# A change to a kernel

A Trainium2 kernel in raw Bass. Each change is traced through the code before it is run; then its result is given, and at the end why.

## The inputs

From the reference program:

~~~python
kernel_name = 'mk_xattn_seq_d2_seqx_r4_508bf0'
~~~

The reference program's inputs, by name, type and shape:

~~~text
x: float32 [2, 512, 256]
ctx_1024: float32 [2, 1024, 256]
L0_xattn_sa_wq: float32 [256, 256]
L0_xattn_sa_bq: float32 [256]
L0_xattn_sa_wk: float32 [256, 256]
L0_xattn_sa_bk: float32 [256]
L0_xattn_sa_wv: float32 [256, 256]
L0_xattn_sa_bv: float32 [256]
L0_xattn_sa_wo: float32 [256, 256]
L0_xattn_sa_bo: float32 [256]
L0_xattn_ca_wq: float32 [256, 256]
L0_xattn_ca_bq: float32 [256]
L0_xattn_ca_wk: float32 [256, 256]
L0_xattn_ca_bk: float32 [256]
L0_xattn_ca_wv: float32 [256, 256]
L0_xattn_ca_bv: float32 [256]
L0_xattn_ca_wo: float32 [256, 256]
L0_xattn_ca_bo: float32 [256]
L0_xattn_ln1_g: float32 [256]
L0_xattn_ln1_b: float32 [256]
L0_xattn_ln2_g: float32 [256]
L0_xattn_ln2_b: float32 [256]
L0_xattn_ln3_g: float32 [256]
L0_xattn_ln3_b: float32 [256]
L0_xattn_router_w: float32 [256, 8]
L0_xattn_router_b: float32 [8]
L0_xattn_e_w1: float32 [8, 256, 1024]
L0_xattn_e_b1: float32 [8, 1024]
L0_xattn_e_w2: float32 [8, 1024, 256]
L0_xattn_e_b2: float32 [8, 256]
L1_xattn_sa_wq: float32 [256, 256]
L1_xattn_sa_wk: float32 [256, 256]
L1_xattn_sa_wv: float32 [256, 256]
L1_xattn_sa_wo: float32 [256, 256]
L1_xattn_samlp_wg: float32 [256, 1024]
L1_xattn_samlp_wu: float32 [256, 1024]
L1_xattn_samlp_wd: float32 [1024, 256]
L1_xattn_ca_wq: float32 [256, 256]
L1_xattn_ca_wk: float32 [256, 256]
L1_xattn_ca_wv: float32 [256, 256]
L1_xattn_ca_wo: float32 [256, 256]
L1_xattn_camlp_wg: float32 [256, 1024]
L1_xattn_camlp_wu: float32 [256, 1024]
L1_xattn_camlp_wd: float32 [1024, 256]
~~~

## The kernel

This version passes the check below. Parts that the changes do not touch are left out, as marked.

~~~python
from contextlib import ExitStack
import numpy as np
from concourse import mybir
F32 = mybir.dt.float32
BF16 = mybir.dt.bfloat16
U32 = mybir.dt.uint32
ALU = mybir.AluOpType
ACT = mybir.ActivationFunctionType
AX = mybir.AxisListType
P = 128
B, S, D = 2, 512, 256
SE = 1024
T = B * S
DC = D // P
TB = S // P
NT = T // P
FF = 1024
FC = FF // P
E = 8
NEG = -1.0e30
EPS = 1e-5
class Signal:
    def __init__(self, sem, known):
        self.sem, self.known, self.count, self.seen = sem, known, 0, {}
    def next(self, label=None, by=1):
        self.count += by
        if label is not None:
            self.seen[label] = self.count
        return self.sem, by
    def when(self, label):
        return self.sem, (self.known[label] if self.known is not None else 1)
    def now(self):
        return self.sem, self.count
class Attention:
    def __init__(self, name, heads, nk, causal, group, split_rows, layer, lead):
        self.name, self.H, self.nk, self.causal, self.G = name, heads, nk, causal, group
        self.HD = D // heads
        self.scale = 1.0 / float(np.sqrt(self.HD))
        self.KT = nk // P
        self.layer = layer
        self.groups = [(b, g) for b in range(B) for g in range(heads // group)]
        self.heads = {(b, g): [g * group + j for j in range(group)] for b, g in self.groups}
        self.lead = lead
    def queries_from(self, kt):
        return kt * P if self.causal else 0
    def keys_to(self, qt):
        return (qt + 1) * P if self.causal else self.nk
# ... lines 48 to 57 left out
        out, at, held = [], 0, []
# ... lines 59 to 80 left out
ATTENTIONS = {
# ... lines 82 to 86 left out
QUERY_PARTS = (0, 0, 1, 1, 0, 2)
KEY_PARTS = (0, 1, 0, 1, 2, 0)
def program(nc, io, known):
    ctx = ExitStack()
    signals = {}
    with ctx:
        def sb(name, shape, dt=F32):
            return ctx.enter_context(nc.sbuf_tensor(name, shape, dt))
        def signal(name):
            s = Signal(ctx.enter_context(nc.semaphore(name)), None if known is None else known[name])
            signals[name] = s
            return s
        ident = sb("ident", [P, P])
# ... lines 100 to 102 left out
        onesb = sb("onesb", [P, P], BF16)
        onesf = sb("onesf", [P, 32])
        minus_half = sb("minus_half", [P, TB])
        expert_no = sb("expert_no", [P, E])
        xT = sb("xT", [P, DC, T])
        xtok = sb("xtok", [P, NT, D])
# ... lines 109 to 111 left out
        vx = sb("vx", [P, 16 * 272 + 16])
# ... lines 113 to 132 left out
        rb = sb("rb", [P, E])
        b1T = sb("b1T", [P, E, FC])
        b2 = sb("b2", [E, D])
        lg = sb("lg", [P, NT, E])
        best = sb("best", [P, NT, 8])
        besti = sb("besti", [P, NT, 8], U32)
        bestf = sb("bestf", [P, NT, 8])
        small = sb("small", [P, 6, NT])
        comb = sb("comb", [P, NT, E])
        comb2 = sb("comb2", [P, NT, E])
        combT = otok[0:E, :, :].rearrange("e t d -> e (t d)")
        a_bank = [ctx.enter_context(nc.psum_tensor(f"a_bank{i}", [P, 2 * 512], F32)) for i in range(2)]
        b_bank = [ctx.enter_context(nc.psum_tensor(f"b_bank{i}", [P, 512], F32)) for i in range(2)]
        o_bank = [ctx.enter_context(nc.psum_tensor(f"o_bank{i}", [P, 512], F32)) for i in range(2)]
        arena_f = arena[:, :].bitcast(F32)
        ctx_in = arena_f[:, 0:16 * D].rearrange("p (t d) -> p t d", t=16)
        w1 = [arena_f[:, 2048 * i:2048 * (i + 1)].rearrange("p (c f) -> p c f", c=DC) for i in range(2)]
        w2 = [arena_f[:, 4096 + 2048 * i:4096 + 2048 * (i + 1)].rearrange("p (c n) -> p c n", c=FC)
              for i in range(2)]
        hT = [arena_f[:, 8192 + 4096 * i:8192 + 4096 * (i + 1)].rearrange("p (c t) -> p c t", c=FC)
              for i in range(2)]
        mlp_w = [arena_f[:, 16384 + 2048 * i:16384 + 2048 * (i + 1)] for i in range(3)]
        gate = arena_f[:, 22528:22528 + 1024].rearrange("p (i t) -> p i t", i=2)
        def q_stack(a, b, i=0):
            n = a.H * S
            base = (b * 3 + i) * n if a.layer else b * n
            return arena[:, base:base + n].rearrange("p (h t) -> p h t", h=a.H)
# ... lines 160 to 163 left out
        def m_rows(b):
            return arena[:, 28672 + b * 2048:28672 + (b + 1) * 2048].rearrange("p (h t) -> p h t", h=4)
        def v_head(a, tile, h):
            if a.layer:
                return vx[:, tile * D + h * 64:tile * D + h * 64 + 64]
            return vx[:, tile * 272 + h * 17:tile * 272 + h * 17 + 32]
        scratch_q = nc.dram_tensor("scratch_q", (4, 3, D, T), BF16, kind="Internal").ap()
        scratch_k = nc.dram_tensor("scratch_k", (4, 3, D, B * SE), BF16, kind="Internal").ap()
        a_full = signal("a_full")
        b_full = signal("b_full")
        pv_done = signal("pv_done")
        pe_past = signal("pe_past")
        a_free = signal("a_free")
        vec = signal("vec")
        b_free = signal("b_free")
        act_done = signal("act_done")
        pool_done = signal("pool_done")
        load = {n: signal("load_" + n) for n in
                ("x", "ctx", "wsa0", "wca0", "wsa1", "wca1", "rows", "mlp_sa1", "mlp_ca1")}
        w_load = [signal(f"load_w{i}") for i in range(2)]
        part_out = [signal(f"part_out{i}") for i in range(2)]
        stack_in = [signal(f"stack_in{i}") for i in range(4)]
        shift_in = [signal(f"shift_in{i}") for i in range(2)]
        stored = signal("stored")
        att_index = {n: i for i, n in enumerate(ATTENTIONS)}
        split_jobs = []
        for n, a in ATTENTIONS.items():
            split_jobs += [(n, "k", u) for u in range(B * a.nk // S)]
# ... lines 192 to 195 left out
        b_turn = {} if known is None else known["_b_turn"]
        def a_slot(key):
            return a_bank[a_turn.get(key, 0)]
        def b_slot(key):
            return b_bank[b_turn.get(key, 0)]
        block = ctx.enter_context(nc.Block())
        @block.tensor
        def _(pe):
            def take_a(key):
                if len(a_keys) >= 2:
                    pe.wait_ge(*a_free.when(a_keys[-2]))
                a_keys.append(key)
                return a_bank[(len(a_keys) - 1) % 2]
            def take_b(key):
                if len(b_keys) >= 2:
                    pe.wait_ge(*b_free.when(b_keys[-2]))
                b_keys.append(key)
                return b_bank[(len(b_keys) - 1) % 2]
            def turn(key, tiles):
                pair = take_a(key)
                for t, tile in enumerate(tiles):
                    for c in range(DC):
                        mm = pe.transpose(pair[:, c * S + t * P:c * S + (t + 1) * P],
                                          tile[:, c * P:(c + 1) * P], ident[:, :])
                mm.then_inc(*a_full.next(key))
# ... lines 221 to 370 left out
            def attend(name):
                a = ATTENTIONS[name]
                pe.wait_ge(*load["w" + name].when("all"))
                projections(a, wset[att_index[name] % 2])
                attention(a)
                pe.wait_ge(*a_free.when(a_keys[-1]))
# ... lines 377 to 380 left out
            pair = take_a(key)
            pe.wait_ge(*load["rows"].when("all"))
            for t in range(NT):
                for c in range(DC):
                    mm = pe.matmul(pair[:, t * E:(t + 1) * E], xT[:, c, t * P:(t + 1) * P], rw[:, c, :],
                                   start=(c == 0), stop=(c == DC - 1))
            mm.then_inc(*a_full.next(key))
            def expert_hidden(e, hf):
                if hf == 0:
                    pe.wait_ge(*w_load[e % 2].when(e))
                for f in range(FC):
                    bank = take_b(("h", e, hf, f))
                    for c in range(DC):
                        mm = pe.matmul(bank[:, :], w1[e % 2][:, c, f * P:(f + 1) * P],
                                       xT[:, c, hf * S:(hf + 1) * S], start=(c == 0), stop=(c == DC - 1))
                    mm.then_inc(*b_full.next(("h", e, hf, f)))
            def expert_out(e, hf):
                pair = take_a(("eo", e, hf))
                pe.wait_ge(*b_free.when(("h", e, hf, FC - 1)))
                for t in range(TB):
                    for f in range(FC):
                        mm = pe.matmul(pair[:, t * D:(t + 1) * D], hT[hf][:, f, t * P:(t + 1) * P],
                                       w2[e % 2][:, f, :], start=(f == 0), stop=(f == FC - 1))
                mm.then_inc(*a_full.next(("eo", e, hf)))
            expert_hidden(0, 0)
            pair = take_a(("combT",))
            pe.wait_ge(*vec.when("comb"))
            for t in range(NT):
                mm = pe.transpose(pair[0:E, t * P:(t + 1) * P], comb[:, t, :], ident[:, :])
# ... lines 410 to 415 left out
                    mm = pe.matmul(pair[:, t * D:(t + 1) * D], combT[:, at:at + P], b2[:, :],
                                   start=True, stop=True)
                mm.then_inc(*a_full.next(("b2", b)))
            order = [(e, hf) for e in range(E) for hf in range(B)]
            for i, (e, hf) in enumerate(order):
                if i + 1 < len(order):
                    expert_hidden(*order[i + 1])
                expert_out(e, hf)
            for b in range(B):
                pe.wait_ge(*pool_done.when(("ln", "moe", b)))
                turn(("turn", b, "moe"), [xtok[:, b * TB + t, :] for t in range(TB)])
            pe.wait_ge(*a_free.when(a_keys[-1]))
            def mlp(name):
                wg = mlp_w[0].rearrange("p (c f) -> p c f", c=DC)
                wu = mlp_w[1].rearrange("p (c f) -> p c f", c=DC)
                wd = mlp_w[2].rearrange("p (c n) -> p c n", c=FC)
                pe.wait_ge(*load["mlp_" + name].when("all"))
                for hf in range(B):
                    for f in range(FC):
                        bank = take_b(("g", name, hf, f))
                        for c in range(DC):
                            mm = pe.matmul(bank[:, :], wg[:, c, f * P:(f + 1) * P], xT[:, c, hf * S:(hf + 1) * S],
                                           start=(c == 0), stop=(c == DC - 1))
                        mm.then_inc(*b_full.next(("g", name, hf, f)))
                        pair = take_a(("u", name, hf, f))
                        for c in range(DC):
                            mm = pe.matmul(pair[:, 0:S], wu[:, c, f * P:(f + 1) * P], xT[:, c, hf * S:(hf + 1) * S],
                                           start=(c == 0), stop=(c == DC - 1))
                        mm.then_inc(*a_full.next(("u", name, hf, f)))
                for hf in range(B):
                    pair = take_a(("down", name, hf))
                    pe.wait_ge(*a_free.when(("u", name, hf, FC - 1)))
                    for dc in range(DC):
                        for f in range(FC):
                            mm = pe.matmul(pair[:, dc * S:(dc + 1) * S], wd[:, f, dc * P:(dc + 1) * P],
                                           hT[hf][:, f, :], start=(f == 0), stop=(f == FC - 1))
                    mm.then_inc(*a_full.next(("down", name, hf)))
                pe.wait_ge(*a_free.when(a_keys[-1]))
# ... lines 454 to 466 left out
        def _(dve):
            def copy_T(key, dst):
                dve.wait_ge(*a_full.when(key))
                dve.tensor_copy(dst, a_slot(key)[:, :].rearrange("p (c t) -> p c t", c=DC))\
                   .then_inc(*a_free.next(key))
# ... lines 472 to 517 left out
            def normalise_rows(b, name):
                for t in range(TB):
                    dve.bn_stats(stats[:, t, :], xtok[:, b * TB + t, :]).then_inc(*vec.next())
                dve.wait_ge(*vec.now())
                for t in range(TB):
                    dve.bn_aggr(mv[:, t, :], stats[:, t, :]).then_inc(*vec.next())
                dve.wait_ge(*vec.now())
                dve.tensor_scalar(var[:, :], mv[:, :, 1], EPS, None, ALU.add)\
                   .then_inc(*vec.next(("var", name, b)))
                dve.wait_ge(*pool_done.when(("rstd", name, b)))
                for t in range(TB):
                    x = xtok[:, b * TB + t, :]
                    dve.tensor_scalar(x, x, mv[:, t, 0:1], rstd[:, t:t + 1], ALU.subtract, ALU.mult)\
                       .then_inc(*vec.next(("centred", name, b)))
# ... lines 532 to 619 left out
            for u in range(B * SE // S):
                copy_T(("ctx", u), ctxT[:, :, u * S:(u + 1) * S])
            dve.wait_ge(*load["rows"].when("all"))
            for name in ("sa0", "ca0"):
                projections(name)
                attention(ATTENTIONS[name])
            def link(ins):
                ins.then_inc(*vec.next())
                dve.wait_ge(*vec.now())
            key = ("router",)
            dve.wait_ge(*a_full.when(key))
            dve.tensor_tensor(lg[:, :, :], a_slot(key)[:, 0:NT * E].rearrange("p (t e) -> p t e", e=E),
                              rb[:, :].unsqueeze(1).to_broadcast([P, NT, E]), ALU.add)\
               .then_inc(*a_free.next(key))
            dve.wait_ge(*a_free.now())
            link(dve.tensor_reduce(small[:, 0, :], lg[:, :, :], AX.X, ALU.max))
            dve.tensor_tensor(lg[:, :, :], lg[:, :, :], small[:, 0, :].unsqueeze(2).to_broadcast([P, NT, E]),
                              ALU.subtract).then_inc(*vec.next("logits"))
            dve.wait_ge(*act_done.when("router_exp"))
# ... lines 639 to 642 left out
            for t in range(NT):
                dve.max(best[:, t, :], lg[:, t, :]).then_inc(*vec.next())
            dve.wait_ge(*vec.now())
            dve.tensor_tensor(small[:, 3, :], best[:, :, 1], best[:, :, 0], ALU.subtract)\
               .then_inc(*vec.next("gap"))
            for t in range(NT):
                dve.max_index(besti[:, t, :], best[:, t, :], lg[:, t, :]).then_inc(*vec.next())
            dve.wait_ge(*vec.now())
            link(dve.tensor_copy(bestf[:, :, :], besti[:, :, :]))
            dve.wait_ge(*act_done.when("gap_exp"))
            link(dve.tensor_scalar(small[:, 4, :], small[:, 3, :], 1.0, None, ALU.add))
            link(dve.reciprocal(small[:, 4, :], small[:, 4, :]))
            link(dve.tensor_tensor(small[:, 5, :], small[:, 3, :], small[:, 4, :], ALU.mult))
            for t in range(NT):
                dve.tensor_scalar(comb[:, t, :], expert_no[:, :], bestf[:, t, 0:1], small[:, 4, t:t + 1],
                                  ALU.is_equal, ALU.mult).then_inc(*vec.next())
                dve.tensor_scalar(comb2[:, t, :], expert_no[:, :], bestf[:, t, 1:2], small[:, 5, t:t + 1],
                                  ALU.is_equal, ALU.mult).then_inc(*vec.next())
            dve.wait_ge(*vec.now())
            dve.tensor_tensor(comb[:, :, :], comb[:, :, :], comb2[:, :, :], ALU.add).then_inc(*vec.next("comb"))
            dve.wait_ge(*a_full.when(("combT",)))
            dve.tensor_copy(combT[:, :], a_slot(("combT",))[0:E, :]).then_inc(*a_free.next(("combT",)))
            for b in range(B):
                key = ("b2", b)
                dve.wait_ge(*a_full.when(key))
                x = xtok[:, b * TB:(b + 1) * TB, :]
                dve.tensor_tensor(x, a_slot(key)[:, :].rearrange("p (t d) -> p t d", t=TB), x, ALU.add)\
                   .then_inc(*a_free.next(key))
            dve.wait_ge(*a_free.now())
            for e in range(E):
                for hf in range(B):
                    key = ("eo", e, hf)
                    dve.wait_ge(*a_full.when(key))
                    if e:
                        dve.wait_ge(*a_free.when(("eo", e - 1, hf)))
                    for t in range(TB):
                        x = xtok[:, hf * TB + t, :]
                        ins = dve.scalar_tensor_tensor(out=x, in0=a_slot(key)[:, t * D:(t + 1) * D],
                                                       scalar=comb[:, hf * TB + t, e:e + 1], in1=x,
                                                       op0=ALU.mult, op1=ALU.add)
                        ins.then_inc(*(a_free.next(key) if t == TB - 1 else vec.next()))
            dve.wait_ge(*a_free.now())
            for b in range(B):
                normalise_rows(b, "moe")
                if b == 0:
                    continue
            for b in range(B):
                copy_T(("turn", b, "moe"), xT[:, :, b * S:(b + 1) * S])
            def mlp(name):
                for hf in range(B):
                    for f in range(FC):
                        key = ("u", name, hf, f)
                        dve.wait_ge(*a_full.when(key))
                        dve.wait_ge(*b_free.when(("g", name, hf, f)))
                        dve.tensor_tensor(hT[hf][:, f, :], a_slot(key)[:, 0:S], gate[:, f % 2, :], ALU.mult)\
                           .then_inc(*a_free.next(key))
                for hf in range(B):
                    key = ("down", name, hf)
                    dve.wait_ge(*a_full.when(key))
                    x = xT[:, :, hf * S:(hf + 1) * S]
                    dve.tensor_tensor(x, a_slot(key)[:, :].rearrange("p (c t) -> p c t", c=DC), x, ALU.add)\
                       .then_inc(*a_free.next(key))
                dve.wait_ge(*a_free.now())
            for name in ("sa1", "ca1"):
                projections(name)
# ... lines 708 to 717 left out
        def _(act):
            def exps(a):
                for step in a.steps():
# ... lines 721 to 724 left out
                    w = S - a.queries_from(kt)
                    act.wait_ge(*b_full.when(key))
                    if n >= 4:
                        act.wait_ge(*pv_done.when((a.name, n - 4)))
                    act.activation(probs[:, n % 4, 0:w], b_slot(key)[:, 0:w], ACT.Exp, scale=a.scale)\
                       .then_inc(*b_free.next(key))
            exps(ATTENTIONS["sa0"])
            exps(ATTENTIONS["ca0"])
            act.wait_ge(*vec.when("logits"))
            act.activation(lg[:, :, :], lg[:, :, :], ACT.Exp).then_inc(*act_done.next("router_exp"))
            act.wait_ge(*vec.when("gap"))
            act.activation(small[:, 3, :], small[:, 3, :], ACT.Exp).then_inc(*act_done.next("gap_exp"))
            for e in range(E):
                for hf in range(B):
                    for f in range(FC):
                        key = ("h", e, hf, f)
                        act.wait_ge(*b_full.when(key))
                        if f == 0 and e:
                            act.wait_ge(*a_full.when(("eo", e - 1, hf)))
                        act.activation(hT[hf][:, f, :], b_slot(key)[:, :], ACT.Gelu, bias=b1T[:, e, f:f + 1])\
                           .then_inc(*b_free.next(key))
            def silus(name):
                for hf in range(B):
                    for f in range(FC):
                        key = ("g", name, hf, f)
                        act.wait_ge(*b_full.when(key))
                        n = hf * FC + f
                        if n >= 2:
                            act.wait_ge(*a_free.when(("u", name, (n - 2) // FC, (n - 2) % FC)))
                        act.activation(gate[:, f % 2, :], b_slot(key)[:, :], ACT.Silu).then_inc(*b_free.next(key))
            exps(ATTENTIONS["sa1"])
            silus("sa1")
# ... lines 757 to 759 left out
        def _(pool):
            for t, v in ((ident, 0.0), (identb, 0.0), (mask_q, 0.0), (mask_k, 0.0)):
                pool.memset(t[:, :], v).then_inc(*pool_done.next())
            pool.memset(onesb[:, :], 1.0).then_inc(*pool_done.next())
            pool.memset(onesf[:, :], 1.0).then_inc(*pool_done.next())
            pool.memset(minus_half[:, :], -0.5).then_inc(*pool_done.next())
            pool.iota(expert_no[:, :], pattern=[[1, E]], base=0, channel_multiplier=0,
                      allow_small_or_imprecise_dtypes=True).then_inc(*pool_done.next())
            pool.wait_ge(*pool_done.now())
            for m in (ident, identb):
                pool.affine_select(out=m[:, :], in_=m[:, :], compare_op=ALU.not_equal, fill=1.0, base=0,
                                   pattern=[[-1, P]], channel_multiplier=1).then_inc(*pool_done.next())
            pool.affine_select(out=mask_q[:, :], in_=mask_q[:, :], compare_op=ALU.is_ge, fill=NEG, base=0,
                               pattern=[[-1, P]], channel_multiplier=1).then_inc(*pool_done.next())
            pool.affine_select(out=mask_k[:, :], in_=mask_k[:, :], compare_op=ALU.is_ge, fill=NEG, base=0,
                               pattern=[[1, P]], channel_multiplier=-1).then_inc(*pool_done.next())
            pool.memset(vx[:, :], 1.0).then_inc(*pool_done.next("constants"))
            pool.wait_ge(*a_full.when(("ctx", B * SE // S - 1)))
            pool.memset(arena[96:99, 16384:49152], 1.0).then_inc(*pool_done.next("shift_ones"))
            def add_bo(name):
                if name == "sa0":
                    pool.wait_ge(*load["rows"].when("all"))
                    pool.wait_ge(*a_full.when(("x", B - 1)))
                else:
                    pool.wait_ge(*a_full.when(("turn", B - 1, "sa0")))
                pool.wait_ge(*pool_done.now())
                r = row[name[:2] + "_bo"][:, :].unsqueeze(1).to_broadcast([P, NT, D])
                pool.tensor_tensor(xtok[:, :, :], xtok[:, :, :], r, ALU.add).then_inc(*pool_done.next(("bo", name)))
            def layernorm(name, ln, b):
                pool.wait_ge(*vec.when(("var", name, b)))
                pool.tensor_tensor(rstd[:, :], var[:, :], minus_half[:, :], ALU.pow)\
                    .then_inc(*pool_done.next(("rstd", name, b)))
                pool.wait_ge(*vec.when(("centred", name, b)))
                x = xtok[:, b * TB:(b + 1) * TB, :]
                pool.tensor_tensor(x, x, row[ln + "_g"][:, :].unsqueeze(1).to_broadcast([P, TB, D]), ALU.mult)\
                    .then_inc(*pool_done.next())
                pool.wait_ge(*pool_done.now())
                pool.tensor_tensor(x, x, row[ln + "_b"][:, :].unsqueeze(1).to_broadcast([P, TB, D]), ALU.add)\
                    .then_inc(*pool_done.next(("ln", name, b)))
            for name, ln in (("sa0", "ln1"), ("ca0", "ln2")):
                add_bo(name)
                for b in range(B):
                    layernorm(name, ln, b)
            for b in range(B):
                layernorm("moe", "ln3", b)
            for b in range(B):
                pool.wait_ge(*a_full.when(("eo", E - 1, B - 1)))
                pool.memset(m_rows(b), 0.0).then_inc(*pool_done.next(("m_zero", "sa1")))
            pool.wait_ge(*a_full.when(("down", "sa1", B - 1)))
            for b in range(B):
                pool.memset(m_rows(b), 0.0).then_inc(*pool_done.next(("m_zero", "ca1")))
        @block.sync
        def _(sp):
            def loads(name, pairs):
                for dst, src in pairs:
                    sp.dma_start(dst, src).then_inc(*load[name].next("all", 16))
            def weights(name):
                pre = "L%s_xattn_%s_w" % (name[2], name[:2])
                i = att_index[name]
                return [(wset[i % 2][:, n], io[pre + c].rearrange("(c p) n -> p c n", p=P))
                        for n, c in enumerate("qkvo")]
# ... lines 821 to 831 left out
                     (b2[:, :], io[L0 + "e_b2"]),
                     (rw[:, :, :], io[L0 + "router_w"].rearrange("(c p) n -> p c n", p=P))])
            loads("wca0", weights("ca0"))
            def stack(name):
                a = ATTENTIONS[name]
                ai = att_index[name]
                jobs = [j for j in split_jobs if j[0] == name]
                if name == "ca0":
                    sp.wait_ge(*a_free.when(("heads", B - 1, "sa0")))
                if name == "ca1":
                    sp.wait_ge(*a_full.when(("down", "sa1", B - 1)))
                for _, which, u in jobs:
                    i = split_no[name, which, u]
                    scr = (scratch_q if which == "q" else scratch_k)[ai]
                    sp.wait_ge(*vec.when(("split", i)))
                    for c in range(DC):
                        sp.dma_start(scr[:, c * P:(c + 1) * P, u * S:(u + 1) * S].rearrange("r p t -> p r t"),
                                     parts[:, i % 2, c]).then_inc(*part_out[i % 2].next(i, 16))
                    sp.wait_ge(*part_out[i % 2].now())
                    per = a.nk // S if which == "k" else 1
                    b, t0 = u // per, (u % per) * S
                    if name == "sa0" and i == 0:
                        sp.wait_ge(*a_full.when(("ctx", B * SE // S - 1)))
                    if name == "sa1":
                        sp.wait_ge(*a_full.when(("eo", E - 1, B - 1)))
                    order = QUERY_PARTS if which == "q" else KEY_PARTS
                    for r, part in enumerate(order):
                        src = scr[part, :, u * S:(u + 1) * S].rearrange("(h d) t -> d h t", d=a.HD)
                        if a.layer == 0:
                            st = (q_stack if which == "q" else k_stack)(a, b)
                            dst = st[r * 16:(r + 1) * 16, :, t0:t0 + S]
                        elif which == "q":
                            dst = q_stack(a, b, r // 2)[(r % 2) * 64:(r % 2) * 64 + 64, :, t0:t0 + S]
                        else:
                            if r in (2, 3):
                                continue
                            dst = k_stack(a, b, 0 if r < 2 else 1)[(r % 2) * 64:(r % 2) * 64 + 64, :, t0:t0 + S]
                        sp.dma_start(dst, src).then_inc(*stack_in[ai].next("all", 16))
            def shifts(name):
                a = ATTENTIONS[name]
                for gi, (b, g) in enumerate(a.groups):
                    sp.wait_ge(*vec.when(("shift", name, gi)))
                    if gi == 0:
                        sp.wait_ge(*pool_done.when(("m_zero", name) if a.layer else "shift_ones"))
                    for r in range(3):
                        rows = m_rows(b) if a.layer else q_stack(a, b)
                        at = r if a.layer else 96 + r
                        dst = rows[at:at + 1, g * a.G:(g + 1) * a.G, :]
                        sp.dma_start(dst, shiftb[0:a.G, r, :])\
                          .then_inc(*shift_in[gi % 2].next((name, gi), 16))
            stack("sa0")
            shifts("sa0")
            stack("ca0")
            sp.wait_ge(*a_free.when(("proj", B - 1, "sa0")))
            loads("wsa1", weights("sa1"))
            shifts("ca0")
            sp.wait_ge(*a_free.when(("proj", B - 1, "ca0")))
            loads("wca1", weights("ca1"))
            for e in range(E):
                if e >= 2:
                    sp.wait_ge(*a_full.when(("eo", e - 2, B - 1)))
                sp.dma_start(w1[e % 2], io[L0 + "e_w1"][e].rearrange("(c p) f -> p c f", p=P))\
                  .then_inc(*w_load[e % 2].next(e, 16))
                sp.dma_start(w2[e % 2], io[L0 + "e_w2"][e].rearrange("(f p) n -> p f n", p=P))\
                  .then_inc(*w_load[e % 2].next(e, 16))
            def mlp_weights(name):
                pre = "L1_xattn_" + name[:2] + "mlp_w"
                loads("mlp_" + name, [
                    (mlp_w[0].rearrange("p (c f) -> p c f", c=DC), io[pre + "g"].rearrange("(c p) f -> p c f", p=P)),
                    (mlp_w[1].rearrange("p (c f) -> p c f", c=DC), io[pre + "u"].rearrange("(c p) f -> p c f", p=P)),
                    (mlp_w[2].rearrange("p (c n) -> p c n", c=FC), io[pre + "d"].rearrange("(f p) n -> p f n", p=P))])
            stack("sa1")
            shifts("sa1")
            sp.wait_ge(*a_free.when(("heads", B - 1, "sa1")))
            mlp_weights("sa1")
            stack("ca1")
            shifts("ca1")
            sp.wait_ge(*a_free.when(("down", "sa1", B - 1)))
            mlp_weights("ca1")
            for b in range(B):
                sp.wait_ge(*a_free.when(("out", b)))
                sp.dma_start(io["out"][b].rearrange("(t p) d -> p t d", p=P), xtok[:, b * TB:(b + 1) * TB, :])\
                  .then_inc(*stored.next("out", 16))
            sp.wait_ge(*stored.now())
    seen = {n: s.seen for n, s in signals.items()}
# ... lines 917 to 919 left out
def kernel(**inputs):
# ... lines 921 to 925 left out
    def build(known):
        nc = _bacc.Bacc("TRN2", target_bir_lowering=False, num_devices=1)
        io = {name[3:]: nc.dram_tensor(name, a.shape, _mybir.dt.from_np(a.dtype), kind="ExternalInput").ap()
              for name, a in arrays.items()}
        io["out"] = nc.dram_tensor("out", (B, S, D), F32, kind="ExternalOutput").ap()
# ... lines 931 to 936 left out
~~~

## The check

Each version is built for the chip and then run in the instruction-level simulator with its race detector on. The run must end, and the outputs must be finite and agree with the reference within bounds. A version can fail by a data race, a semaphore race, a deadlock, NaN or inf, wrong values, a read of memory that it has not written, or a refusal by the build. The simulator fills memory that was never written with NaN and refuses most reads of bytes that still belong to an earlier tile.

## Change 1, to the kernel above

~~~diff
--- before.py
+++ after.py
@@ -1,6 +1,7 @@
 from contextlib import ExitStack
 import numpy as np
 from concourse import mybir
+from concourse.bass import DynSlice, IndirectOffsetOnAxis
 F32 = mybir.dt.float32
 BF16 = mybir.dt.bfloat16
 U32 = mybir.dt.uint32
@@ -19,6 +20,10 @@
 E = 8
 NEG = -1.0e30
 EPS = 1e-5
+TOP = 2
+SLOT = 256
+SLOTS = (TOP * T + E * (SLOT - 1)) // SLOT
+ST = SLOT // P
 class Signal:
     def __init__(self, sem, known):
         self.sem, self.known, self.count, self.seen = sem, known, 0, {}
@@ -133,13 +138,29 @@
         rb = sb("rb", [P, E])
         b1T = sb("b1T", [P, E, FC])
         b2 = sb("b2", [E, D])
-        lg = sb("lg", [P, NT, E])
-        best = sb("best", [P, NT, 8])
-        besti = sb("besti", [P, NT, 8], U32)
-        bestf = sb("bestf", [P, NT, 8])
         small = sb("small", [P, 6, NT])
-        comb = sb("comb", [P, NT, E])
-        comb2 = sb("comb2", [P, NT, E])
+        below = sb("below", [P, P], BF16)
+        placed = sb("placed", [P, TOP, NT])
+        place_no = sb("place_no", [P, TOP, NT], U32)
+        slot_no = sb("slot_no", [1, SLOTS])
+        slot_ef = sb("slot_ef", [1, SLOTS])
+        slot_e = sb("slot_e", [1, SLOTS], U32)
+        def table(n, *shape, at=[0]):
+            view = vx[:, at[0]:at[0] + n]
+            at[0] += n
+            names = "abc"[:len(shape)]
+            return view.rearrange("p (%s) -> p %s" % (" ".join(names), " ".join(names)), **dict(zip(names, shape)))
+        lg = table(NT * E, NT, E)
+        best = table(NT * 8, NT, 8)
+        besti = table(NT * 8, NT, 8).bitcast(U32)
+        bestf = table(NT * 8, NT, 8)
+        comb = table(NT * E, NT, E)
+        chosen = table(TOP * NT * E, TOP, NT, E)
+        chosenb = table(NT * E // 2, NT * E // 2).bitcast(BF16).rearrange("p (t e) -> p t e", e=E)
+        rank = table((NT + 1) * E, NT + 1, E)
+        ends = table(4 * (4 + E), 4, 4 + E)
+        place = table(NT * E, NT, E)
+        past = table(SLOTS * E, SLOTS, E)[0:1]
         combT = otok[0:E, :, :].rearrange("e t d -> e (t d)")
         a_bank = [ctx.enter_context(nc.psum_tensor(f"a_bank{i}", [P, 2 * 512], F32)) for i in range(2)]
         b_bank = [ctx.enter_context(nc.psum_tensor(f"b_bank{i}", [P, 512], F32)) for i in range(2)]
@@ -151,6 +172,17 @@
               for i in range(2)]
         hT = [arena_f[:, 8192 + 4096 * i:8192 + 4096 * (i + 1)].rearrange("p (c t) -> p c t", c=FC)
               for i in range(2)]
+        hS = [arena_f[:, 8192 + 2048 * i:8192 + 2048 * (i + 1)].rearrange("p (c t) -> p c t", c=FC)
+              for i in range(2)]
+        xS = [arena_f[:, 16384 + 512 * i:16384 + 512 * (i + 1)].rearrange("p (t d) -> p t d", t=ST)
+              for i in range(2)]
+        yS = [arena_f[:, 17408 + 512 * i:17408 + 512 * (i + 1)].rearrange("p (t d) -> p t d", t=ST)
+              for i in range(2)]
+        xST = [arena_f[:, 18432 + 512 * i:18432 + 512 * (i + 1)].rearrange("p (c t) -> p c t", c=DC)
+               for i in range(2)]
+        back = arena_f[:, 19456:19456 + TOP * NT * D].rearrange("p (k t d) -> p k t d", k=TOP, t=NT)
+        b1S = [arena_f[:, 23552 + 8 * i:23552 + 8 * (i + 1)] for i in range(2)]
+        zeros = arena_f[:, 4096:4096 + ST * D].rearrange("p (t d) -> p t d", t=ST)
         mlp_w = [arena_f[:, 16384 + 2048 * i:16384 + 2048 * (i + 1)] for i in range(3)]
         gate = arena_f[:, 22528:22528 + 1024].rearrange("p (i t) -> p i t", i=2)
         def q_stack(a, b, i=0):
@@ -168,6 +200,8 @@
                 return vx[:, tile * D + h * 64:tile * D + h * 64 + 64]
             return vx[:, tile * 272 + h * 17:tile * 272 + h * 17 + 32]
         scratch_q = nc.dram_tensor("scratch_q", (4, 3, D, T), BF16, kind="Internal").ap()
+        sent = nc.dram_tensor("sent", (SLOTS * SLOT, D), F32, kind="Internal").ap()
+        computed = nc.dram_tensor("computed", (SLOTS * SLOT, D), F32, kind="Internal").ap()
         scratch_k = nc.dram_tensor("scratch_k", (4, 3, D, B * SE), BF16, kind="Internal").ap()
         a_full = signal("a_full")
         b_full = signal("b_full")
@@ -185,6 +219,12 @@
         stack_in = [signal(f"stack_in{i}") for i in range(4)]
         shift_in = [signal(f"shift_in{i}") for i in range(2)]
         stored = signal("stored")
+        zeroed = signal("zeroed")
+        sent_out = signal("sent_out")
+        b1_load = [signal(f"b1_load{i}") for i in range(2)]
+        slot_in = [signal(f"slot_in{i}") for i in range(2)]
+        slot_out = [signal(f"slot_out{i}") for i in range(2)]
+        back_in = [signal(f"back_in{i}") for i in range(B)]
         att_index = {n: i for i, n in enumerate(ATTENTIONS)}
         split_jobs = []
         for n, a in ATTENTIONS.items():
@@ -385,24 +425,39 @@
                     mm = pe.matmul(pair[:, t * E:(t + 1) * E], xT[:, c, t * P:(t + 1) * P], rw[:, c, :],
                                    start=(c == 0), stop=(c == DC - 1))
             mm.then_inc(*a_full.next(key))
-            def expert_hidden(e, hf):
-                if hf == 0:
-                    pe.wait_ge(*w_load[e % 2].when(e))
+            pair = take_a(("rank",))
+            pe.wait_ge(*vec.when("chosen"))
+            for t in range(NT):
+                pe.matmul(pair[:, (t + 1) * E:(NT + 1) * E], onesb[:, :],
+                          chosenb[:, t, :].unsqueeze(1).to_broadcast([P, NT - t, E]),
+                          start=(t == 0), stop=False, skip_group_check=True)
+            pe.matmul(pair[:, 0:NT * E], below[:, :], chosenb[:, :, :].rearrange("p t e -> p (t e)"),
+                      start=False, stop=True, skip_group_check=True).then_inc(*a_full.next(("rank",)))
+            def slot_turn(s):
+                pair = take_a(("xs", s))
+                pe.wait_ge(*slot_in[s % 2].when(s))
+                for t in range(ST):
+                    for c in range(DC):
+                        mm = pe.transpose(pair[:, c * SLOT + t * P:c * SLOT + (t + 1) * P],
+                                          xS[s % 2][:, t, c * P:(c + 1) * P], ident[:, :])
+                mm.then_inc(*a_full.next(("xs", s)))
+            def slot_hidden(s):
+                pe.wait_ge(*w_load[s % 2].when(s))
+                pe.wait_ge(*a_free.when(("xs", s)))
                 for f in range(FC):
-                    bank = take_b(("h", e, hf, f))
+                    bank = take_b(("h", s, f))
                     for c in range(DC):
-                        mm = pe.matmul(bank[:, :], w1[e % 2][:, c, f * P:(f + 1) * P],
-                                       xT[:, c, hf * S:(hf + 1) * S], start=(c == 0), stop=(c == DC - 1))
-                    mm.then_inc(*b_full.next(("h", e, hf, f)))
-            def expert_out(e, hf):
-                pair = take_a(("eo", e, hf))
-                pe.wait_ge(*b_free.when(("h", e, hf, FC - 1)))
-                for t in range(TB):
+                        mm = pe.matmul(bank[:, 0:SLOT], w1[s % 2][:, c, f * P:(f + 1) * P],
+                                       xST[s % 2][:, c, :], start=(c == 0), stop=(c == DC - 1))
+                    mm.then_inc(*b_full.next(("h", s, f)))
+            def slot_result(s):
+                pair = take_a(("eo", s))
+                pe.wait_ge(*b_free.when(("h", s, FC - 1)))
+                for t in range(ST):
                     for f in range(FC):
-                        mm = pe.matmul(pair[:, t * D:(t + 1) * D], hT[hf][:, f, t * P:(t + 1) * P],
-                                       w2[e % 2][:, f, :], start=(f == 0), stop=(f == FC - 1))
-                mm.then_inc(*a_full.next(("eo", e, hf)))
-            expert_hidden(0, 0)
+                        mm = pe.matmul(pair[:, t * D:(t + 1) * D], hS[s % 2][:, f, t * P:(t + 1) * P],
+                                       w2[s % 2][:, f, :], start=(f == 0), stop=(f == FC - 1))
+                mm.then_inc(*a_full.next(("eo", s)))
             pair = take_a(("combT",))
             pe.wait_ge(*vec.when("comb"))
             for t in range(NT):
@@ -416,11 +471,13 @@
                     mm = pe.matmul(pair[:, t * D:(t + 1) * D], combT[:, at:at + P], b2[:, :],
                                    start=True, stop=True)
                 mm.then_inc(*a_full.next(("b2", b)))
-            order = [(e, hf) for e in range(E) for hf in range(B)]
-            for i, (e, hf) in enumerate(order):
-                if i + 1 < len(order):
-                    expert_hidden(*order[i + 1])
-                expert_out(e, hf)
+            slot_turn(0)
+            slot_hidden(0)
+            for s in range(SLOTS):
+                if s + 1 < SLOTS:
+                    slot_turn(s + 1)
+                    slot_hidden(s + 1)
+                slot_result(s)
             for b in range(B):
                 pe.wait_ge(*pool_done.when(("ln", "moe", b)))
                 turn(("turn", b, "moe"), [xtok[:, b * TB + t, :] for t in range(TB)])
@@ -632,6 +689,7 @@
                               rb[:, :].unsqueeze(1).to_broadcast([P, NT, E]), ALU.add)\
                .then_inc(*a_free.next(key))
             dve.wait_ge(*a_free.now())
+            dve.wait_ge(*pool_done.when("router_constants"))
             link(dve.tensor_reduce(small[:, 0, :], lg[:, :, :], AX.X, ALU.max))
             dve.tensor_tensor(lg[:, :, :], lg[:, :, :], small[:, 0, :].unsqueeze(2).to_broadcast([P, NT, E]),
                               ALU.subtract).then_inc(*vec.next("logits"))
@@ -653,39 +711,75 @@
             link(dve.tensor_scalar(small[:, 4, :], small[:, 3, :], 1.0, None, ALU.add))
             link(dve.reciprocal(small[:, 4, :], small[:, 4, :]))
             link(dve.tensor_tensor(small[:, 5, :], small[:, 3, :], small[:, 4, :], ALU.mult))
-            for t in range(NT):
-                dve.tensor_scalar(comb[:, t, :], expert_no[:, :], bestf[:, t, 0:1], small[:, 4, t:t + 1],
-                                  ALU.is_equal, ALU.mult).then_inc(*vec.next())
-                dve.tensor_scalar(comb2[:, t, :], expert_no[:, :], bestf[:, t, 1:2], small[:, 5, t:t + 1],
-                                  ALU.is_equal, ALU.mult).then_inc(*vec.next())
+            for k in range(TOP):
+                dve.tensor_tensor(chosen[:, k], expert_no[:, :].unsqueeze(1).to_broadcast([P, NT, E]),
+                                  bestf[:, :, k].unsqueeze(2).to_broadcast([P, NT, E]), ALU.is_equal)\
+                   .then_inc(*vec.next())
             dve.wait_ge(*vec.now())
-            dve.tensor_tensor(comb[:, :, :], comb[:, :, :], comb2[:, :, :], ALU.add).then_inc(*vec.next("comb"))
+            dve.tensor_tensor(chosenb[:, :, :], chosen[:, 0], chosen[:, 1], ALU.add).then_inc(*vec.next("chosen"))
+            link(dve.tensor_tensor(comb[:, :, :], chosen[:, 0], small[:, 4, :].unsqueeze(2).to_broadcast([P, NT, E]),
+                                   ALU.mult))
+            link(dve.tensor_tensor(place[:, :, :], chosen[:, 1], small[:, 5, :].unsqueeze(2).to_broadcast([P, NT, E]),
+                                   ALU.mult))
+            dve.tensor_tensor(comb[:, :, :], comb[:, :, :], place[:, :, :], ALU.add).then_inc(*vec.next("comb"))
+            dve.memset(ends[:, :, :], 0.0).then_inc(*vec.next())
+            dve.wait_ge(*a_full.when(("rank",)))
+            dve.tensor_copy(rank[:, :, :], a_slot(("rank",))[:, 0:(NT + 1) * E].rearrange("p (t e) -> p t e", e=E))\
+               .then_inc(*a_free.next(("rank",)))
+            dve.wait_ge(*a_free.now())
+            dve.wait_ge(*vec.now())
+            need = ends[:, 0, 4:4 + E]
+            link(dve.tensor_scalar(need, rank[:, NT, :], 0.0, None, ALU.is_gt))
+            for k in range(1, T // SLOT):
+                link(dve.scalar_tensor_tensor(out=need, in0=rank[:, NT, :], scalar=float(k * SLOT), in1=need,
+                                              op0=ALU.is_gt, op1=ALU.add))
+            for i, by in enumerate((1, 2, 4)):
+                link(dve.tensor_tensor(ends[:, i + 1, 4:4 + E], ends[:, i, 4:4 + E],
+                                       ends[:, i, 4 - by:4 - by + E], ALU.add))
+            link(dve.tensor_tensor(past[:, :, :], ends[0:1, 3, 4:4 + E].unsqueeze(1).to_broadcast([1, SLOTS, E]),
+                                   slot_no[:, :].unsqueeze(2).to_broadcast([1, SLOTS, E]), ALU.is_le))
+            link(dve.tensor_reduce(slot_ef[:, :], past[:, :, :], AX.X, ALU.add))
+            link(dve.tensor_scalar(slot_ef[:, :], slot_ef[:, :], float(E - 1), None, ALU.min))
+            dve.tensor_copy(slot_e[:, :], slot_ef[:, :]).then_inc(*vec.next("slot_e"))
+            link(dve.scalar_tensor_tensor(out=rank[:, 0:NT, :], in0=ends[:, 3, 3:3 + E].unsqueeze(1).to_broadcast([P, NT, E]),
+                                          scalar=float(SLOT), in1=rank[:, 0:NT, :], op0=ALU.mult, op1=ALU.add))
+            for k in range(TOP):
+                link(dve.tensor_tensor(place[:, :, :], chosen[:, k], rank[:, 0:NT, :], ALU.mult))
+                link(dve.tensor_reduce(placed[:, k, :], place[:, :, :], AX.X, ALU.add))
+            dve.tensor_copy(place_no[:, :, :], placed[:, :, :]).then_inc(*vec.next("places"))
             dve.wait_ge(*a_full.when(("combT",)))
             dve.tensor_copy(combT[:, :], a_slot(("combT",))[0:E, :]).then_inc(*a_free.next(("combT",)))
             for b in range(B):
                 key = ("b2", b)
                 dve.wait_ge(*a_full.when(key))
+                if b == 0:
+                    dve.wait_ge(*sent_out.when("all"))
                 x = xtok[:, b * TB:(b + 1) * TB, :]
                 dve.tensor_tensor(x, a_slot(key)[:, :].rearrange("p (t d) -> p t d", t=TB), x, ALU.add)\
                    .then_inc(*a_free.next(key))
-            dve.wait_ge(*a_free.now())
-            for e in range(E):
-                for hf in range(B):
-                    key = ("eo", e, hf)
-                    dve.wait_ge(*a_full.when(key))
-                    if e:
-                        dve.wait_ge(*a_free.when(("eo", e - 1, hf)))
-                    for t in range(TB):
-                        x = xtok[:, hf * TB + t, :]
-                        ins = dve.scalar_tensor_tensor(out=x, in0=a_slot(key)[:, t * D:(t + 1) * D],
-                                                       scalar=comb[:, hf * TB + t, e:e + 1], in1=x,
-                                                       op0=ALU.mult, op1=ALU.add)
-                        ins.then_inc(*(a_free.next(key) if t == TB - 1 else vec.next()))
-            dve.wait_ge(*a_free.now())
-            for b in range(B):
+            def slot_turned(s):
+                dve.wait_ge(*a_full.when(("xs", s)))
+                dve.tensor_copy(xST[s % 2], a_slot(("xs", s))[:, 0:DC * SLOT].rearrange("p (c t) -> p c t", c=DC))\
+                   .then_inc(*a_free.next(("xs", s)))
+            slot_turned(0)
+            for s in range(SLOTS):
+                if s + 1 < SLOTS:
+                    slot_turned(s + 1)
+                key = ("eo", s)
+                dve.wait_ge(*a_full.when(key))
+                if s >= 2:
+                    dve.wait_ge(*slot_out[s % 2].when(s - 2))
+                dve.tensor_copy(yS[s % 2], a_slot(key)[:, 0:ST * D].rearrange("p (t d) -> p t d", t=ST))\
+                   .then_inc(*a_free.next(key))
+            for b in range(B):
+                dve.wait_ge(*back_in[b].when("all"))
+                for k in range(TOP):
+                    for t in range(b * TB, (b + 1) * TB):
+                        x = xtok[:, t, :]
+                        dve.scalar_tensor_tensor(out=x, in0=back[:, k, t, :], scalar=small[:, 4 + k, t:t + 1], in1=x,
+                                                 op0=ALU.mult, op1=ALU.add).then_inc(*vec.next())
+                    dve.wait_ge(*vec.now())
                 normalise_rows(b, "moe")
-                if b == 0:
-                    continue
             for b in range(B):
                 copy_T(("turn", b, "moe"), xT[:, :, b * S:(b + 1) * S])
             def mlp(name):
@@ -734,15 +828,15 @@
             act.activation(lg[:, :, :], lg[:, :, :], ACT.Exp).then_inc(*act_done.next("router_exp"))
             act.wait_ge(*vec.when("gap"))
             act.activation(small[:, 3, :], small[:, 3, :], ACT.Exp).then_inc(*act_done.next("gap_exp"))
-            for e in range(E):
-                for hf in range(B):
-                    for f in range(FC):
-                        key = ("h", e, hf, f)
-                        act.wait_ge(*b_full.when(key))
-                        if f == 0 and e:
-                            act.wait_ge(*a_full.when(("eo", e - 1, hf)))
-                        act.activation(hT[hf][:, f, :], b_slot(key)[:, :], ACT.Gelu, bias=b1T[:, e, f:f + 1])\
-                           .then_inc(*b_free.next(key))
+            for s in range(SLOTS):
+                act.wait_ge(*b1_load[s % 2].when(s))
+                for f in range(FC):
+                    key = ("h", s, f)
+                    act.wait_ge(*b_full.when(key))
+                    if f == 0 and s >= 2:
+                        act.wait_ge(*a_full.when(("eo", s - 2)))
+                    act.activation(hS[s % 2][:, f, :], b_slot(key)[:, 0:SLOT], ACT.Gelu, bias=b1S[s % 2][:, f:f + 1])\
+                       .then_inc(*b_free.next(key))
             def silus(name):
                 for hf in range(B):
                     for f in range(FC):
@@ -774,7 +868,15 @@
             pool.affine_select(out=mask_k[:, :], in_=mask_k[:, :], compare_op=ALU.is_ge, fill=NEG, base=0,
                                pattern=[[1, P]], channel_multiplier=-1).then_inc(*pool_done.next())
             pool.memset(vx[:, :], 1.0).then_inc(*pool_done.next("constants"))
+            pool.memset(zeros, 0.0).then_inc(*pool_done.next("zeros"))
+            pool.memset(below[:, :], 1.0).then_inc(*pool_done.next())
+            pool.wait_ge(*pool_done.now())
+            pool.affine_select(out=below[:, :], in_=below[:, :], compare_op=ALU.is_ge, fill=0.0, base=-1,
+                               pattern=[[1, P]], channel_multiplier=-1).then_inc(*pool_done.next())
+            pool.iota(slot_no[:, :], pattern=[[1, SLOTS]], base=0, channel_multiplier=0,
+                      allow_small_or_imprecise_dtypes=True).then_inc(*pool_done.next("router_constants"))
             pool.wait_ge(*a_full.when(("ctx", B * SE // S - 1)))
+            pool.wait_ge(*pool_done.now())
             pool.memset(arena[96:99, 16384:49152], 1.0).then_inc(*pool_done.next("shift_ones"))
             def add_bo(name):
                 if name == "sa0":
@@ -800,10 +902,23 @@
                 add_bo(name)
                 for b in range(B):
                     layernorm(name, ln, b)
+            pool.wait_ge(*vec.when("places"))
+            pool.wait_ge(*zeroed.when("all"))
+            for t in range(NT):
+                for k in range(TOP):
+                    pool.indirect_dma_start(sent, IndirectOffsetOnAxis(ap=place_no[:, k, t:t + 1], axis=0),
+                                            xtok[:, t, :], None).then_inc(*sent_out.next("all", 16))
+            for s in range(SLOTS - 2, SLOTS):
+                pool.wait_ge(*slot_out[s % 2].when(s))
+            for t in range(NT):
+                for k in range(TOP):
+                    pool.indirect_dma_start(back[:, k, t, :], None, computed,
+                                            IndirectOffsetOnAxis(ap=place_no[:, k, t:t + 1], axis=0))\
+                        .then_inc(*back_in[t // TB].next("all", 16))
             for b in range(B):
                 layernorm("moe", "ln3", b)
             for b in range(B):
-                pool.wait_ge(*a_full.when(("eo", E - 1, B - 1)))
+                pool.wait_ge(*a_full.when(("eo", SLOTS - 1)))
                 pool.memset(m_rows(b), 0.0).then_inc(*pool_done.next(("m_zero", "sa1")))
             pool.wait_ge(*a_full.when(("down", "sa1", B - 1)))
             for b in range(B):
@@ -832,6 +947,10 @@
                      (b2[:, :], io[L0 + "e_b2"]),
                      (rw[:, :, :], io[L0 + "router_w"].rearrange("(c p) n -> p c n", p=P))])
             loads("wca0", weights("ca0"))
+            sp.wait_ge(*pool_done.when("zeros"))
+            for s in range(SLOTS):
+                sp.dma_start(sent[s * SLOT:(s + 1) * SLOT, :].rearrange("(t p) d -> p t d", p=P), zeros)\
+                  .then_inc(*zeroed.next("all", 16))
             def stack(name):
                 a = ATTENTIONS[name]
                 ai = att_index[name]
@@ -851,9 +970,10 @@
                     per = a.nk // S if which == "k" else 1
                     b, t0 = u // per, (u % per) * S
                     if name == "sa0" and i == 0:
+                        sp.wait_ge(*zeroed.when("all"))
                         sp.wait_ge(*a_full.when(("ctx", B * SE // S - 1)))
                     if name == "sa1":
-                        sp.wait_ge(*a_full.when(("eo", E - 1, B - 1)))
+                        sp.wait_ge(*a_full.when(("eo", SLOTS - 1)))
                     order = QUERY_PARTS if which == "q" else KEY_PARTS
                     for r, part in enumerate(order):
                         src = scr[part, :, u * S:(u + 1) * S].rearrange("(h d) t -> d h t", d=a.HD)
@@ -887,13 +1007,31 @@
             shifts("ca0")
             sp.wait_ge(*a_free.when(("proj", B - 1, "ca0")))
             loads("wca1", weights("ca1"))
-            for e in range(E):
-                if e >= 2:
-                    sp.wait_ge(*a_full.when(("eo", e - 2, B - 1)))
-                sp.dma_start(w1[e % 2], io[L0 + "e_w1"][e].rearrange("(c p) f -> p c f", p=P))\
-                  .then_inc(*w_load[e % 2].next(e, 16))
-                sp.dma_start(w2[e % 2], io[L0 + "e_w2"][e].rearrange("(f p) n -> p f n", p=P))\
-                  .then_inc(*w_load[e % 2].next(e, 16))
+            sp.wait_ge(*vec.when("slot_e"))
+            def store_results(s):
+                sp.wait_ge(*a_free.when(("eo", s)))
+                sp.dma_start(computed[s * SLOT:(s + 1) * SLOT, :].rearrange("(t p) d -> p t d", p=P), yS[s % 2])\
+                  .then_inc(*slot_out[s % 2].next(s, 16))
+            for s in range(SLOTS):
+                if s >= 2:
+                    sp.wait_ge(*a_full.when(("eo", s - 2)))
+                e = sp.value_load(slot_e[0:1, s:s + 1], min_val=0, max_val=E - 1)
+                sp.dma_start(w1[s % 2], io[L0 + "e_w1"][DynSlice(e, 1)].rearrange("e (c p) f -> p (e c) f", p=P))\
+                  .then_inc(*w_load[s % 2].next(s, 16))
+                sp.dma_start(w2[s % 2], io[L0 + "e_w2"][DynSlice(e, 1)].rearrange("e (f p) n -> p (e f) n", p=P))\
+                  .then_inc(*w_load[s % 2].next(s, 16))
+                sp.dma_start(b1S[s % 2], b1T[:, DynSlice(e, 1), :].rearrange("p e f -> p (e f)"))\
+                  .then_inc(*b1_load[s % 2].next(s, 16))
+                if s == 0:
+                    sp.wait_ge(*sent_out.when("all"))
+                if s >= 2:
+                    sp.wait_ge(*a_full.when(("xs", s - 2)))
+                sp.dma_start(xS[s % 2], sent[s * SLOT:(s + 1) * SLOT, :].rearrange("(t p) d -> p t d", p=P))\
+                  .then_inc(*slot_in[s % 2].next(s, 16))
+                if s >= 2:
+                    store_results(s - 2)
+            store_results(SLOTS - 2)
+            store_results(SLOTS - 1)
             def mlp_weights(name):
                 pre = "L1_xattn_" + name[:2] + "mlp_w"
                 loads("mlp_" + name, [
~~~

### Trace

1. Diff in order.
   - Constants: TOP=2, SLOT=256, SLOTS=(2048+2040)//256=15, ST=2.
   - SBUF: router tables move into `vx`; `below`, `placed`, `place_no`, `slot_no`, `slot_ef`, `slot_e` are new.
   - Arena views: `hS`, `xS`, `yS`, `xST`, `back`, `b1S`, `zeros`.
   - DRAM: `sent`, `computed`. Ten more semaphores.
   - PE: rank matmuls, slot turn, hidden, result.
   - DVE: placement arithmetic, slot copies, combine. ACT: Gelu per slot.
   - Pool: zeros, `below`, `slot_no`, scatters, gathers.
   - SP: zero fill, register-selected weights, slot loads and stores.

2. Tables in `vx`. The sizes are 64·5 (lg, best, besti, bestf, comb) + 128 + 32 + 72 + 48 + 64 + 120 = 784 columns, below 4368. `at=[0]` is a default made anew on each call of `program`, so the second build starts at 0. Is `vx` still being read when `lg` is written? The first write follows `dve.wait_ge(*a_full.when(key))` for router, and PE issues those matmuls after ca0's attention; TensorE matmuls complete in program order. Later use by sa1 comes on DVE after the moe turns, behind PE's combT transposes. Standalone SBUF shrinks: 1536 bytes leave, 564 arrive.

3. Arena ranges, in f32 columns: w1/w2 0–8192, hS 8192–12288, xS 16384–17408, yS to 18432, xST to 19456, back to 23552, b1S to 23568. The shift memset shows at least 49152 bf16 = 24576 f32, so all fit. Every new writer there but that of `zeros` (step 4) follows the router, hence layer 0 attention: SP waits `vec.when("slot_e")`; the others follow from it.

4. `zeros`, 4096–4608 f32, is bf16 8192–9216, inside q_stack of b=1 in layer 0 (n=16·512=8192). `ctx_in` ends at 4096. SP waits "zeros", issues 15 DMAs (240 on `zeroed`), and at sa0 i==0 waits 240 before any stack DMA. The shift memset starts at bf16 16384. No overlap in time. Pool reaches "zeros" before its ctx wait, so SP cannot block there.

5. `below`. affine_select keeps where -1 + j - p ≥ 0, so it is one for p<j. A wait stands between its memset and the select. PE reads it after "chosen", which follows DVE's "router_constants" wait; that count includes the select.

6. Rank PSUM. Does the later start=False matmul add to stale data? t=0 writes columns 8–72 with start=True; the Trainium skill's PSUM page says such a matmul clears bits over the whole 2 KiB bank. Columns 0–8 are then clear and `below` overwrites them; 8–64 accumulate. t=7 adds to 64–72. Column block 8 is thus the total, block t the count of earlier tokens. All 72 columns lie in one bank. Both operands are bf16 ones and zeros, and the sums are exact in fp32. The moving operand is 64 elements in 3-D against a 2-D output of 64 at t=0, and 8 against 8 at t=7; the counts match.

7. Placement. `ends` is memset, and `vec.now()` is waited. `need` counts n>0, 256, 512, 768, which is ceil(n/256) up to 1024. Scans by 1, 2, 4 read from pads at 3, 2, 0, all zero. Row 3 from index 3 is the exclusive start. The sum of ceilings is at most 15. For slot s, the count of ends ≤ s gives its expert, with min 7 for unused slots. Places stay below 3840. Each dependent operation goes through `link`, and the unlinked `slot_e` copy writes nothing the next instruction reads. `chosenb` is an elementwise add to bf16, with value 0 or 1.

8. Scatter. Is `xtok` complete? "places" follows router, which follows the ca0 turn and its pool layer norm; these lines are left out for ca0, but xT feeds the router. Pool also waits 240 on `zeroed`. The 16 scatters name distinct rows, since (expert, rank) is unique, so their lack of mutual order does no harm by bytes. DVE overwrites `xtok` for b2 only after `sent_out` = 256. SP reads `sent` after the same wait.

9. PSUM turns. Keys run router, rank, combT, b2 0, b2 1, xs0, xs1, eo0, xs2, eo1, … xs14, eo13, eo14. take_a for xs0 waits b2 0; xs1 waits b2 1; eo0 waits xs0; xs2 waits xs1; eo1 waits eo0. DVE runs turned 0, turned 1, eo0, turned 2, eo1, and at the end turned 14, eo13, eo14. The order agrees on every trip.

10. Slot loop on SP. s=0: weights, b1, then `sent_out`, xS[0]. s=1: no waits. s=2: waits a_full eo0, reloads w1[0], w2[0], b1S[0]. Could ACT still read b1S[0]? eo0 is behind `b_free.when(("h", 0, 7))`, so no. It waits xs0, reloads xS[0], then waits a_free eo0 and stores yS[0]. s=3 waits eo1, which needs xs2; that load was issued at s=2. DVE at s=2 waits slot_out[0]≥16, already issued. s=14: waits eo12, needing xs13, issued. Then stores 13 and 14. No cycle.

11. Semaphores with DMAs. slot_in[0] reaches 32 from a DMA issued only after xs0, which waited 16. w_load takes two per slot, label value 32, and slot 2's follow eo0. slot_out[0]: store 2 follows a_free eo2, whose copy waited 16. Final waits are 112 for slot 13 and 128 for slot 14, so all 15 results are in `computed` before gathers.

12. Buffers inside the loop. xST[0] is rewritten after a_full xs2, issued behind hidden(0). hS[0] for s=2 waits a_full eo0. PE reads xST after a_free xs; hS after b_free h. These close.

13. Dynamic slices. `e` of size 1 merges with c: strides 262144 and 131072 with count 2 are contiguous. SP reads `slot_e` after its vec wait. Values are 0–7. b1T is sliced along the free dimension, leaving partitions alone.

14. The removed `dve.wait_ge(*a_free.now())` after b2: does the combine read `xtok` too early? xs1's bank turn waits a_free b2 1, and DVE waits a_full xs1. Closed. The other removed `a_free` waits: the k=0 round is followed by `vec.now()`, then k=1, then another before bn_stats.

15. Combine. Gathers issue before Pool's moe layer norm, 8 per batch, so back_in is 128. Scalars small 4 and 5 match k. The bias b2 was added through comb, which holds both weights. Batch 1's combine touches other tiles than Pool's batch 0 norm. In normalise_rows(1), bn_aggr into `mv` follows a `vec.now()` that covers "centred" 0.

16. Aftermath. stack sa1 waits eo14. q_stack ends at 6144 f32; k_stack is left out. m_rows begin at 14336. Neither printed view touches `back`. mlp weights over yS and back wait sa1's heads, after DVE's combine; `gate` over `back` comes after the moe turns.

17. Nothing printed gives a fault. The riskiest new access is the set of unordered scatters into `sent` read back by slot. It is bounded by unique places and by `sp.wait_ge(*sent_out.when("all"))`. What remains open is how the builder takes the register-sliced views and how the detector treats indirect writes. The forecast is a pass.

Verdict before the run: it passes the check (chance of passing: 77 in 100).

### Result

The version passed the check.

## Why change 1 passed

A near version failed with a data race:

~~~text
RaceCondition: Serialization hazard (Pool instruction with Q7 core 6 writing SBUF partitions 96-111 then Pool instruction with Q7 core 0 writing SBUF partitions 96-111): the earlier instruction is Pool instruction #21 and engine Pool is only synchronized with Pool instructions through #20 when the current instruction issues; two Q7 cores both reading, or both writing, the same 16 SBUF partitions at the same time can corrupt data and hang the Pool engine (seen on trn2 hardware). Make the Pool engine wait for the earlier instruction's completion before it issues the current one.
Earlier instruction:
[cut]
~~~

From that version to this one:

~~~diff
--- before.py
+++ after.py
@@ -877,4 +877,5 @@
                       allow_small_or_imprecise_dtypes=True).then_inc(*pool_done.next("router_constants"))
             pool.wait_ge(*a_full.when(("ctx", B * SE // S - 1)))
+            pool.wait_ge(*pool_done.now())
             pool.memset(arena[96:99, 16384:49152], 1.0).then_inc(*pool_done.next("shift_ones"))
             def add_bo(name):
~~~

The place most easily broken is on Pool, just before `pool.memset(arena[96:99, 16384:49152], 1.0)`. This change adds `pool.affine_select(out=below[:, :], ...)` after the inner `pool.wait_ge(*pool_done.now())`, followed by the `slot_no` iota. The settled rule counts Q7 cores from the operand's start partition. Core 6 therefore writes partitions 96-111 of `below`, and core 0 writes the same partitions for the operand that starts at 96.

The wait on `a_full` for ctx does not visibly cover the select. Before the change, it likely covered the earlier Pool work through PE's wait on "constants" (left-out lines). The new instructions come after that label.

The line that keeps this right is the second `pool.wait_ge(*pool_done.now())` that this change adds, the one directly before the shift memset. The near version lacks it, and the message reports core 6 then core 0 on 96-111, synchronized through #20 but not #21. The message names no operands. #21 is the `below` select, because `slot_no` has one partition and the `below` memset is already waited on. The rule comes from the message. The skill's GPSIMD page supports it by stating that consecutive Pool instructions are no barrier between cores. The bytes differ, so this is a core-access hazard and not an overlap of data.

The trace in hindsight. The forecast was right, but no step tested what decides the pair. Step 4 checked the shift memset only for byte overlap with `zeros`. Step 5 followed `below` only to PE. Neither asked which Q7 cores meet on partitions 96-111, and step 1 did not list the added wait. Recounted: 784 table columns, 15 slots, 240 and 256 on the DMA semaphores, final waits 112 and 128. Step 17 placed the greatest risk in the scatters, which missed this one. Step 8 leaned on the left-out lines of the ca0 turn, though Pool's ca0 layer norm is printed, and step 16 on the unseen `k_stack`. The pass settles the doubts about register-sliced views in the build and about indirect writes under the simulator's detector; a run on the chip is not run.

To carry over. When Pool instructions are added ahead of one whose operand starts at a partition other than 0, recount the Q7 cores from each start partition and require a wait on the last added instruction's completion, even where the bytes are disjoint.
